# A change to a kernel

A Trainium2 kernel in raw Bass. Each change is traced through the code before it is run; then its result is given, and at the end why.

## The inputs

From the reference program:

~~~python
kernel_name = 'mk_gnn_resnorm_d2_gnn_r8_f70c3b'
~~~

The reference program's inputs, by name, type and shape:

~~~text
x: float32 [1250, 512]
src: int32 [21250]
dst: int32 [21250]
node_vec1: float32 [1250, 1]
L0_gnn_W1: float32 [512, 1024]
L0_gnn_b1: float32 [1024]
L0_gnn_W2: float32 [1024, 512]
L0_gnn_b2: float32 [512]
L0_gnn_eps: float32 [1]
L1_gnn_f_w1: float32 [64, 16]
L1_gnn_f_b1: float32 [16]
L1_gnn_f_w2: float32 [16, 16]
L1_gnn_f_b2: float32 [16]
L1_gnn_s1_w: float32 [4, 16, 512]
L1_gnn_s1_b: float32 [4, 512]
L1_gnn_b1_w: float32 [4, 16, 512]
L1_gnn_b1_b: float32 [4, 512]
L1_gnn_wq: float32 [4, 512, 512]
L1_gnn_bq: float32 [4, 512]
L1_gnn_wk: float32 [4, 512, 512]
L1_gnn_bk: float32 [4, 512]
L1_gnn_wv: float32 [4, 512, 512]
L1_gnn_bv: float32 [4, 512]
L1_gnn_wo: float32 [4, 512, 512]
L1_gnn_bo: float32 [4, 512]
L1_gnn_s2_w: float32 [4, 16, 512]
L1_gnn_s2_b: float32 [4, 512]
L1_gnn_b2_w: float32 [4, 16, 512]
L1_gnn_b2_b: float32 [4, 512]
L1_gnn_m_w1: float32 [4, 512, 512]
L1_gnn_m_b1: float32 [4, 512]
L1_gnn_m_w2: float32 [4, 512, 512]
L1_gnn_m_b2: float32 [4, 512]
~~~

## The kernel

This version passes the check below. Parts that the changes do not touch are left out, as marked.

~~~python
from contextlib import ExitStack
import numpy as np
import concourse.bass as bass
from concourse import mybir
ALU = mybir.AluOpType
ACT = mybir.ActivationFunctionType
AX = mybir.AxisListType
F32 = mybir.dt.float32
F32R = mybir.dt.float32r
BF16 = mybir.dt.bfloat16
F16 = mybir.dt.float16
I32 = mybir.dt.int32
P = 128
N = 1250
D = 512
E = 21250
H1 = 1024
L = 4
H = 4
KD = D // P
NT = -(-N // P)
# ... lines 22 to 28 stand in the diff
EPS = 1e-5
BANK = 512
ROUND = 12582912.0
TWO_PI = (6.28125, 0.0019353071693331003, 1.0253131677018246e-11)
GROUPS = [(0, 512), (512, 512), (1024, N - 1024)]
TILES_OF = [range(0, 4), range(4, 8), range(8, NT)]
NG = NT // 2
UNITS = [(g, h, s) for g in range(NG) for h in range(H) for s in range(2)]
# ... lines 37 to 49 stand in the diff
    for i in range(NT + 1 + late):
        if i < NT:
            jobs.append((product, i, 0))
        if norm0 and 1 <= i <= NT:
            jobs.append(("N0", i - 1, 0))
        if i >= 1 + late:
            jobs += [("FS", i - 1 - late, 0), ("FB", i - 1 - late, 0)]
        if i == 4:
            jobs.append(("W", weights, 0))
        if i >= 3 + late:
            jobs.append(("T", i - 3 - late, 0))
    jobs += [(dense, m, 0) for m in range(KD)]
# ... lines 62 to 70 stand in the diff
    for t in range(2, NT):
        jobs.insert(jobs.index(("WO", t - 2, 0)), ("OS", t, 0))
    return after(jobs, ("M1", 1, 1), ("W", "M2", 0))
def qkv_jobs(product, norm0=False):
    jobs = turned_and_dense(product, "Q", "Q", norm0)
    jobs = after(jobs, ("Q", 1, 1), ("W", "K", 0))
    jobs += [("K", m, g) for g in range(3) for m in range(KD)]
    jobs = after(jobs, ("K", KD - 1, 1), ("W", "V", 0))
    jobs += [("V", t, 0) for t in range(NT)]
    for gh in range(2):
        jobs = after(jobs, ("V", 2 + gh, 0), ("QP", gh, 0))
# ... lines 82 to 84 left out
class Counts:
    def __init__(self, jobs, before=None):
        self.jobs, self.products, self.before = jobs, [], before
        first = before.next_bank if before else 0
        self.made, self.act_out, self.dve_out, self.bank = {}, {}, {}, {}
        made, act, dve = before.end if before else (0, 0, 0)
        for kind, a, b in jobs:
# ... lines 92 to 102 left out
        self.end = (made, act, dve)
# ... lines 104 to 112 left out
        self.made, self.act, self.dve, self.block = made, act, dve, block
def gnn_kernel(nc, x_in, src, dst, noise, W1, b1, W2, b2, eps0, f_w1, f_b1, f_w2, f_b2, s1_w, s1_b,
               b1_w, b1_b, wq, bq, wk, bk, wv, bv, wo, bo, s2_w, s2_b, b2_w, b2_b, m_w1, m_b1,
               m_w2, m_b2, out):
    l0 = Counts(l0_jobs())
    qkv0 = Counts(qkv_jobs("Y", norm0=True), l0)
    wo_m1 = Counts(wo_m1_jobs())
    m2_qkv = Counts(qkv_jobs("M2"), wo_m1)
    m2_last = Counts(m2_last_jobs(), wo_m1)
# ... lines 122 to 134 left out
    last = now(L - 1)
# ... lines 136 to 145 left out
    with ExitStack() as ctx:
        def sb(name, shape, dt=F32):
            return ctx.enter_context(nc.sbuf_tensor(name, shape, dt))
        def sem(name):
            return ctx.enter_context(nc.semaphore(name))
        ident = sb("ident", [P, P])
        ones = sb("ones", [P, P])
        rep = sb("rep", [P, P])
        stat6 = sb("stat6", [P, NT, 6])
        mv = sb("mv", [P, NT, 2])
        rstd = sb("rstd", [P, NT])
# ... lines 157 to 159 left out
        edge = sb("edge", [ET, 2, NEP])
        eps1 = sb("eps1", [P, 1])
        table = sb("table", [1, 3, NT], I32)
        col_bias = sb("col_bias", [P, 3, KD])
        l0_bias = sb("l0_bias", [P, H1 // P])
        f_bias = sb("f_bias", [16, 2])
        SLAB = [("x", 20480), ("cond", 5120), ("q", 20480), ("kh", 40960), ("v", 20480), ("yp", 40960), ("q_parts", 4096),
                ("w", 32768), ("y", 6144), ("film", 4096), ("film_raw", 4096), ("row_bias", 6144)]
        base = -(-nc.sbuf_base // 32) * 32
# ... lines 169 to 173 left out
        def at(part, plus, name, shape, dt=F32):
            return nc.alloc_sbuf_tensor_at(name, shape, dt, offset=offset[part] + plus)
        x = at("x", 0, "x", [P, NT, D])
        cond = at("cond", 0, "cond", [96, N], F32R)
        q = at("q", 0, "q", [P, KD, N])
        kh = at("kh", 0, "kh", [P, 2, KD, NP], F32R)
# ... lines 180 to 185 left out
        w = at("w", 0, "w", [P, 2, 2, KD, D], F32R)
        w_raw = at("w", 0, "w_raw", [P, 2, 2, KD, D])
        s = at("w", 16384, "s", [P, 2, NP])
        y = at("y", 0, "y", [P, 3, D])
        film = at("film", 0, "film", [96, 2 * D], F32R)
        film_raw = at("film_raw", 0, "film_raw_t", [96, 2 * D])
# ... lines 192 to 217 stand in the diff
        idx_in, x_in_s, small_in, noise_in = sem("idx_in"), sem("x_loaded"), sem("small_in"), sem("noise_in")
        w1_in, w2_in, b2_in = sem("w1_in"), sem("w2_in"), sem("b2_in")
# ... lines 220 to 228 stand in the diff
            sem("stats_made"), sem("mean_var_ready"), sem("rstd_ready"), sem("ve"), sem("bias_added"))
        l0_twice, l0_ready = sem("x_twice"), sem("l0_normed")
        mask_ln, mask_dve, mask_ready, mask_saved = sem("mask_ln"), sem("mask_dve"), sem("mask_ready"), [sem(f"mask_saved_{n}") for n in range(2)]
        mask_in = [sem(f"mask_in_{n}") for n in range(5)]
        padded, tails_clear = sem("padding_cleared"), sem("tails_clear")
        w_in = [sem("w_in_first"), sem("w_in_second")]
        w_high, w_ready = sem("w_high"), sem("w_ready")
        bqk_in, mb1_in, film_in = sem("bq_bk_in"), sem("m_b1_in"), sem("film_in")
        bv_in, bo_in, mb2_in = sem("bv_in"), sem("bo_in"), sem("m_b2_in")
        film_hi, film_ready = sem("film_high"), sem("film_ready")
        q_high, q_ready = sem("q_high"), sem("q_ready")
        o_high, o_ready = sem("o_high"), sem("o_ready")
        h_high, h_ready = sem("h_high"), sem("h_ready")
        scored, masked, negm_s, exp_done = sem("scored"), sem("masked"), sem("neg_max"), sem("exp_done")
        den_s, rep_ready = sem("denominator"), sem("reciprocal_spread")
        turned, pT_out, summed, head_out = sem("turned"), sem("weights_out"), sem("summed"), sem("head_out")
        x1_saved, x1_in, added, y_out, out_s = sem("x1_saved"), sem("x1_in"), sem("x1_added"), sem("y_out"), sem("out_written")
        passed = sem("passed_waits")
        block = ctx.enter_context(nc.Block())
        @block.sync
        def _(sp):
            for a, ind in enumerate((src, dst)):
# ... lines 251 to 257 stand in the diff
            sp.dma_start(f_bias[:, 1:2], f_b2.rearrange("(p o) -> p o", o=1)).then_inc(small_in, 16)
            sp.dma_start(eps1[:], eps0.rearrange("(o n) -> o n", o=1).broadcast_to([P, 1])).then_inc(small_in, 16)
            sp.dma_start(l0_bias[:], b1.rearrange("(m p) -> p m", p=P), allow_slow_non_contiguous=True).then_inc(small_in, 16)
            sp.dma_start(x[:, 0:NT - 1, :], x_in[0:(NT - 1) * P].rearrange("(t p) d -> p t d", p=P)).then_inc(x_in_s, 16)
            sp.dma_start(x[0:rows(NT - 1), NT - 1, :], x_in[(NT - 1) * P:N]).then_inc(x_in_s, 16)
# ... lines 263 to 278 left out
            load_col(0, bq, 0, bqk_in)
            load_col(1, bk, 0, bqk_in)
            load_col(2, m_b1, 0, mb1_in)
            load_row(0, bv, 0, bv_in)
            load_row(1, bo, 0, bo_in)
# ... lines 284 to 289 stand in the diff
            load_w("Q", wq, 0)
            sp.wait_ge(l0_twice, 2 * NT)
            load_row(2, m_b2, 0, mb2_in)
            for t in range(NT):
                sp.wait_ge(l0_ready, t + 1)
                sp.dma_start(x_first[t * P:t * P + rows(t)], x[0:rows(t), t, :]).then_inc(x1_saved, 16)
            load_w("K", wk, 0)
            def load_mask(t):
                sp.dma_start(masks[MASK_PLACE[t]][:], mask_dram[t]).then_inc(mask_in[MASK_PLACE[t]], 16)
            def attention_loads(jl, c, i):
                sp.wait_ge(made, c.made + jl.made["Q", KD - 1, 2])
                load_w("V", wv, i)
                load_mask(0)
# ... lines 303 to 310 stand in the diff
                sp.wait_ge(film_ready, 2 * i + 1)
                load_film(i, s2_w, s2_b, b2_w, b2_b)
                sp.wait_ge(made, c.made)
                for t in range(2, NT):
                    if t >= 5:
                        old = max(n for n in range(t) if MASK_PLACE[n] == MASK_PLACE[t])
                        sp.wait_ge(masked, i * U + UNITS.index((old // 2, H - 1, old % 2)) + 1)
# ... lines 318 to 330 left out
                if more:
# ... lines 332 to 334 left out
                    sp.wait_ge(h_ready, (i + 1) * 3 * KD)
                    load_row(2, m_b2, i + 1, mb2_in)
                    load_col(2, m_b1, i + 1, mb1_in)
                    sp.wait_ge(made, c.made + m2_qkv.made["M2", NT - 1, 0])
                    load_w("K", wk, i + 1)
                    attention_loads(m2_qkv, c, i + 1)
# ... lines 341 to 347 stand in the diff
            for t in range(NT):
                sp.wait_ge(y_out, t + 1)
                sp.dma_start(out[t * P:t * P + rows(t)], x[0:rows(t), t, :]).then_inc(out_s, 16)
            sp.wait_ge(out_s, 16 * NT)
        @block.gpsimd
# ... lines 353 to 361 stand in the diff
            nc.gpsimd.iota(iota_n[:], [[1, NP]], base=0, channel_multiplier=0,
                           allow_small_or_imprecise_dtypes=True).then_inc(consts, 1)
            nc.gpsimd.iota(tl_i32[:], [[1, NE]], base=0, channel_multiplier=0).then_inc(consts, 1)
            nc.gpsimd.iota(rep[0:32, 0:1].bitcast(I32), [[0, 1]], base=1, channel_multiplier=1).then_inc(consts, 1)
            def rstd_of(t, n):
                R = rows(t)
                pool.wait_ge(mv_ready, n + 1)
                pool.sem_inc(passed)
# ... lines 370 to 380 stand in the diff
                nc.gpsimd.tensor_copy(film[:], film_raw[:]).then_inc(film_hi, 1)
                pool.wait_ge(film_hi, n + 1)
                nc.gpsimd.tensor_tensor(film[64:96, :], film_raw[64:96, :], film[64:96, :].bitcast(F32),
                                        ALU.subtract).then_inc(film_ready, 1)
                pool.wait_ge(film_ready, n + 1)
            pool.wait_ge(made, l0.made["NB", KD - 1, 2])
            pool.wait_ge(x_in_s, 32)
            pool.wait_ge(b2_in, 16)
            for t in range(NT):
                xt = x[0:rows(t), t, :]
# ... lines 391 to 396 stand in the diff
                    rstd_of(t, y_stats(t))
                if t >= 1:
                    rstd_of(t - 1, n0_stats(t - 1))
            def add_bias(t, jl, c, row):
                R = rows(t)
                pool.wait_ge(dve_out, c.dve + jl.dve_out["FS", t, 0])
                nc.gpsimd.tensor_tensor(x[0:R, t, :], x[0:R, t, :], row_bias[0:R, row, :], ALU.add).then_inc(biased, 1)
# ... lines 404 to 435 left out
            with pool.Fori(0, L - 1) as i:
                pool_block(now(i, pool), True)
            pool_block(last, False)
            for t in range(NT):
# ... lines 440 to 456 stand in the diff
                nc.scalar.copy(xT[:, :, t * P:t * P + R],
                               ps[:, l0.bank["XT", t, 0], :].rearrange("p (k r) -> p k r", r=P)[:, :, 0:R]).then_inc(act_out, 1)
            for t in range(NT):
# ... lines 460 to 465 stand in the diff
                    act.wait_ge(mask_ready, NT)
                act.wait_ge(made, l0.made[kind, a, b])
                c0, cn = GROUPS[b]
                nc.scalar.activation(hidden[:, a, c0:c0 + cn], ps[:, l0.bank[kind, a, b], 0:cn], ACT.Relu,
                                     bias=l0_bias[:, a:a + 1]).then_inc(act_out, 1)
# ... lines 471 to 478 left out
            def products(jl, c, norm):
                for kind, a, b in jl.jobs:
# ... lines 481 to 492 left out
                    elif kind in ON_SCALAR:
                        act.wait_ge(made, c.made + jl.made[kind, a, b])
                        bank = ps[:, jl.bank[kind, a, b], :]
# ... lines 496 to 499 left out
                        elif kind == "K":
                            c0, cn = GROUPS[b]
                            if (a, b) == (0, 0):
                                act.wait_ge(bqk_in, c.block * 32 + 64)
                            nc.scalar.activation(kh[:, 0, a, c0:c0 + cn], bank[:, 0:cn], ACT.Identity,
                                                 bias=col_bias[:, 1, a:a + 1]).then_inc(act_out, 1)
                        else:
# ... lines 507 to 512 left out
                            nc.scalar.activation(relu_out[:, n % 2, 0:cn], bank[:, 0:cn], ACT.Relu,
                                                 bias=col_bias[:, 2, a:a + 1]).then_inc(act_out, 1)
# ... lines 515 to 547 left out
            products(wo_m1, last, 2 * L - 1)
        @block.vector
        def _(dve):
            step = [0]
            def chain(ins):
                step[0] += 1
# ... lines 554 to 573 stand in the diff
                nc.vector.tensor_copy(idx_f[0:NE - P, 2 * a + 1, :], idx_rows[0:NE - P, 2 * a + 1, :]).then_inc(tiles_s, 1)
            dve.wait_ge(tiles_s, 4)
            for a, R in ((0, P), (1, NE - P)):
                nc.vector.tensor_reduce(span[0:R, 2 * a:2 * a + 1], idx_f[0:R, 2 + a, :], AX.X, ALU.min).then_inc(tiles_s, 1)
# ... lines 578 to 584 stand in the diff
            dve.wait_ge(tiles_s, 12)
            for j in range(NT):
                nc.vector.tensor_scalar(rel[:, 0, j, :], tl[:, 1, :], float(j * P), None, ALU.is_ge)
                chain(nc.vector.tensor_scalar(rel[:, 1, j, :], tl[:, 0, :], float((j + 1) * P), None, ALU.is_lt))
            chain(nc.vector.tensor_tensor(rel[:, 0], rel[:, 0], rel[:, 1], ALU.mult))
            tiles_b = tl_iota[:].rearrange("p (o t) -> p o t", o=1).broadcast_to([1, NT, NE])
# ... lines 591 to 597 left out
            chain(nc.vector.scalar_tensor_tensor(bounds[:, 0, :], bounds[:, 1, :], -1.0, bounds[:, 0, :], ALU.add, ALU.min))
            chain(nc.vector.tensor_tensor(bounds[:, 1, :], bounds[:, 1, :], bounds[:, 0, :], ALU.subtract))
            chain(nc.vector.tensor_scalar(bounds[:, 1, :], bounds[:, 1, :], 0.25, 0.375, ALU.mult, ALU.add))
            chain(nc.vector.tensor_scalar(bounds[:, 1, :], bounds[:, 1, :], ROUND, ROUND, ALU.add, ALU.subtract))
            chain(nc.vector.memset(bounds[:, 2, 0:1], 0.0))
# ... lines 603 to 646 stand in the diff
                dve.wait_ge(stat_s, n + 1)
                dve.sem_inc(passed)
# ... lines 649 to 655 stand in the diff
                nc.vector.tensor_scalar(mask_out[:, t % 2, :], counts[:, t, :], 0.5, NOTHING, ALU.is_lt,
                                        ALU.mult).then_inc(mask_dve, 1)
                dve.wait_ge(mask_dve, 2 * t + 2)
# ... lines 659 to 677 stand in the diff
                wd = rows(2 * g) + rows(2 * g + 1)
                dve.wait_ge(q_high, i * GH + gh + 1)
                nc.vector.tensor_tensor(q_parts[:, gh % 2, 1, 0:wd], q[:, h, g * 2 * P:g * 2 * P + wd],
                                        q_parts[:, gh % 2, 0, 0:wd].bitcast(F32), ALU.subtract).then_inc(q_ready, 1)
            def products(jl, c, norm):
                before = (norm + 1) * NT
                for kind, a, b in jl.jobs:
# ... lines 685 to 707 left out
                    if kind == "M1":
                        c0, cn = GROUPS[b]
# ... lines 710 to 722 left out
                    bank = ps[:, jl.bank[kind, a, b], :]
                    mine = c.dve + jl.dve_out[kind, a, b]
# ... lines 725 to 729 left out
                    elif kind == "Q":
                        c0, cn = GROUPS[b]
# ... lines 732 to 735 left out
                    elif kind == "K":
                        c0, cn = GROUPS[b]
# ... lines 738 to 745 left out
                    elif kind == "Y":
                        dve.wait_ge(l0_twice, 2 * a + 2)
                        nc.vector.tensor_tensor(x[0:R, a, :], bank[0:R, :], x[0:R, a, :], ALU.add).then_inc(dve_out, 1)
                        dve.wait_ge(dve_out, mine)
                        stats(a, y_stats(a))
                    else:
                        second = kind == "M2"
# ... lines 753 to 760 stand in the diff
                dve.wait_ge(made, c.made + jl.made["FS", a, 0])
                if a >= 3:
                    dve.wait_ge(made, c.made + jl.made["T", a - 3, 0])
                nc.vector.scalar_tensor_tensor(y[0:R, a % 3, :], x[0:R, a, :], mv[0:R, a, 0:1],
                                               ps[0:R, jl.bank["FS", a, 0], :], ALU.subtract, ALU.mult).then_inc(dve_out, 1)
                dve.wait_ge(dve_out, c.dve + jl.dve_out["FS", a, 0])
                dve.wait_ge(made, c.made + jl.made["FB", a, 0])
                nc.vector.scalar_tensor_tensor(y[0:R, a % 3, :], y[0:R, a % 3, :], rstd[0:R, a:a + 1],
                                               ps[0:R, jl.bank["FB", a, 0], :], ALU.mult, ALU.add).then_inc(dve_out, 1)
            def attention(c):
# ... lines 771 to 789 left out
                for u, (g, h, k) in enumerate(UNITS):
# ... lines 791 to 812 left out
                    if u == U // 2:
                        p = w_place("WO")
                        dve.wait_ge(w_high, w_index("WO", i) + 1)
                        nc.vector.tensor_tensor(w[:, p, 1, :, :], w_raw[:, p, 1, :, :], w[:, p, 0, :, :].bitcast(F32),
                                                ALU.subtract).then_inc(w_ready, 1)
            products(qkv0, zero_now, 0)
            with dve.Fori(0, L - 1) as i:
                c = now(i, dve)
                attention(c)
                products(wo_m1, c, 2 * i + 1)
                products(m2_qkv, c, 2 * i + 2)
# ... lines 824 to 844 stand in the diff
                nc.tensor.transpose(ps[0:ET, a, P:NE], idx_f[0:NE - P, 2 * a + 1, :], ident[0:NE - P, 0:NE - P])
            for a in range(2):
# ... lines 847 to 880 stand in the diff
                if old in its.dve_out:
                    pe.wait_ge(dve_out, c.dve + its.dve_out[old])
                elif old is not None:
# ... lines 884 to 889 stand in the diff
                    for k in range(KD):
                        mine = nc.tensor.transpose(bank[:, k * P:k * P + R], x[0:R, a, k * P:(k + 1) * P], ident[0:R, 0:R])
                elif kind == "NB":
                    c0, cn = GROUPS[b]
                    for k in range(NT):
# ... lines 895 to 900 stand in the diff
                        pe.wait_ge(w1_in, 16)
                        pe.wait_ge(dve_out, l0.dve_out["NB", KD - 1, b])
                    for k in range(KD):
                        mine = mm(bank[:, 0:cn], w1_l0[:, k, a * P:(a + 1) * P], q[:, k, c0:c0 + cn],
                                  start=(k == 0), stop=(k == KD - 1))
                mine.then_inc(made, 1)
            PARTS = ((1, 0), (0, 1), (0, 0))
            def three_passes(to, left, right, first=True, final=True):
                for n, (a, b) in enumerate(PARTS):
                    mine = mm(to, left(a), right(b), start=first and n == 0, stop=final and n == 2)
                return mine
            def products(jl, c, norm):
                for kind, a, b in jl.jobs:
                    if kind in STEPS:
                        continue
                    bank = bank_of(jl, (kind, a, b), c)
                    if kind in ("FS", "FB"):
# ... lines 918 to 923 stand in the diff
                        R = rows(a)
                        if a == 0:
                            pe.wait_ge(w2_in, 16)
                        pe.wait_ge(act_out, l0.act_out["H", H1 // P - 1, min(a // 4, 2)])
                        for k in range(H1 // P):
                            mine = mm(bank[0:R, :], hidden[:, k, a * P:a * P + R], w2_l0[:, k, :], start=(k == 0),
                                      stop=(k == H1 // P - 1))
                    elif kind == "T":
                        R = rows(a)
                        pe.wait_ge(dve_out, c.dve + jl.dve_out["FB", a, 0])
                        for k in range(KD):
                            mine = nc.tensor.transpose(bank[:, k * P:k * P + R], y[0:R, a % 3, k * P:(k + 1) * P],
                                                       ident[0:R, 0:R])
                    elif kind in ("Q", "K", "M1"):
                        c0, cn = GROUPS[b]
# ... lines 939 to 943 left out
                        for k in range(KD):
                            mine = three_passes(bank[:, 0:cn], lambda n: w[:, p, n, k, a * P:(a + 1) * P],
                                                lambda n: yT[:, n, k, c0:c0 + cn], k == 0, k == KD - 1)
                    else:
# ... lines 948 to 956 left out
                        for k in range(KD):
                            mine = three_passes(bank[0:R, :], lambda n: left[:, n, k, a * P:a * P + R],
# ... lines 959 to 1036 left out
~~~

## The check

Each version is built for the chip and then run in the instruction-level simulator with its race detector on. The run must end, and the outputs must be finite and agree with the reference within bounds. A version can fail by a data race, a semaphore race, a deadlock, NaN or inf, wrong values, a read of memory that it has not written, or a refusal by the build. The simulator fills memory that was never written with NaN and refuses most reads of bytes that still belong to an earlier tile.

## Change 1, to the kernel above

~~~diff
--- before.py
+++ after.py
@@ -22,7 +22,7 @@
 NP = NT * P
 ET = 125
 NE = E // ET
-BATCH = 2
+HOT = 4
 NEP = 2 * NE + 4
 NOTHING = -1e30
 LOWEST = -1e29
@@ -37,13 +37,21 @@
 def rows(t):
     return min(P, N - t * P)
 ON_SCALAR = ("XT", "H", "M1", "T", "K")
-ON_VECTOR = ("NB", "Y", "WO", "FS", "FB", "T", "M2", "Q", "K", "V")
-STEPS = ("W", "OS", "QP", "N0")
+ON_VECTOR = ("NB", "C1", "C2", "Y", "WO", "FS", "FB", "T", "M2", "Q", "K", "V")
+STEPS = ("W", "OS", "QP", "N0", "SIN", "EXP")
 MASK_PLACE = (0, 1, 2, 3, 4, 0, 2, 3, 4, 0)
+def after(jobs, job, step):
+    n = jobs.index(job) + 1
+    return jobs[:n] + [step] + jobs[n:]
 def l0_jobs():
     jobs = [("XT", t, 0) for t in range(NT)]
     jobs += [("NB", m, g) for g in range(3) for m in range(KD)]
     jobs += [("H", m, g) for g in range(3) for m in range(H1 // P)]
+    for job, step in ((("H", 6, 1), "C2"), (("H", 1, 1), "C1")):
+        for g in (2, 1, 0):
+            jobs = after(jobs, job, (step, g, 0))
+    jobs = after(jobs, ("H", 7, 0), ("SIN", 0, 0))
+    jobs = after(jobs, ("H", 3, 1), ("EXP", 0, 0))
     return jobs
 def turned_and_dense(product, dense, weights, norm0=False):
     jobs, late = [], int(norm0)
@@ -62,9 +70,6 @@
     jobs += [("T", NT - 2, 0), ("T", NT - 1, 0)]
     jobs += [(dense, m, g) for g in (1, 2) for m in range(KD)]
     return jobs
-def after(jobs, job, step):
-    n = jobs.index(job) + 1
-    return jobs[:n] + [step] + jobs[n:]
 def wo_m1_jobs():
     jobs = turned_and_dense("WO", "M1", "M1")
     jobs = [("OS", t, 0) for t in range(2)] + jobs
@@ -192,26 +197,27 @@
         row_bias = at("row_bias", 0, "row_bias_t", [P, 3, D])
         relu_out = v[:, 0:2, :]
         counts = at("kh", 0, "counts", [P, NT, NP])
-        phase = at("kh", 0, "phase", [64, 2, N])
+        phase = at("yp", 20480, "phase", [64, 2, N])
         xT = at("yp", 0, "xT", [P, KD, N])
         mask_out = at("yp", 20480, "mask_out", [P, 2, NP])
         mask_log = at("yp", 30720, "mask_log", [P, 2, NP])
         hidden = at("kh", 0, "hidden", [P, H1 // P, N])
         w1_l0 = at("w", 16384, "w1_l0", [P, KD, H1])
         w2_l0 = at("w", 0, "w2_l0", [P, H1 // P, D])
-        x1 = at("kh", 0, "x1", [P, NT, D])
+        x1 = at("v", 0, "x1", [P, NT, D])
         iota_n = at("yp", 0, "iota_n", [P, NP], F16)
-        hot = at("yp", 2560, "hot", [P, 2 * BATCH, NP + P], BF16)
-        zero = at("yp", 13824, "zero", [1, BANK], BF16)
+        hot = at("yp", 2560, "hot", [P, HOT, NP], BF16)
+        hot_target = at("yp", 12800, "hot_target", [P, HOT, P], BF16)
+        distance = at("yp", 22656, "distance", [P, HOT, P], BF16)
         idx_rows = at("yp", 14848, "idx_rows", [P, 4, ET], I32)
         idx_f = at("yp", 16896, "idx_f", [P, 4, ET])
         span = at("yp", 18944, "span", [P, 4])
         tl = at("yp", 19008, "tl", [1, 2, NE])
         tl_iota = at("yp", 20480, "tl_iota", [1, NE])
         tl_i32 = at("yp", 21504, "tl_i32", [1, NE], I32)
-        bounds = at("yp", 22528, "bounds", [1, 3, NT])
+        bounds = at("yp", 24576, "bounds", [1, 3, NT])
         rel = at("v", 0, "rel_t", [1, 3, NT, NE])
-        emb = at("q", 0, "emb", [64, KD, N])
+        emb = at("v", 0, "emb", [64, KD, N])
         f_mats = at("film_raw", 0, "f_mats", [64, 32])
         ps = ctx.enter_context(nc.psum_tensor("ps", [P, 8, BANK], F32))
         ps_flat = ps[:].rearrange("p b c -> p (b c)")
@@ -220,9 +226,10 @@
         consts = sem("consts")
         idx_t, tiles_s = sem("idx_transposed"), sem("edge_tables")
         dv = sem("dve_step")
-        hot_ready, hot_used = sem("hot_ready"), sem("hot_used")
-        block_counted, counts_out = sem("block_counted"), sem("counts_out")
-        cond_mm, cond_dve, cond_act = sem("cond_mm"), sem("cond_dve"), sem("cond_act")
+        hot_ready, hot_used = sem("hot_sources_ready"), sem("hot_used")
+        distances, targets_ready = sem("distances"), sem("hot_targets_ready")
+        counts_out = sem("counts_out")
+        cond_dve, cond_act = sem("cond_dve"), sem("cond_act")
         made = sem("product_made")
         act_out, dve_out = sem("copied_by_scalar"), sem("copied_by_vector")
         stat_s, mv_ready, rstd_ready, ve_s, biased = (
@@ -251,7 +258,6 @@
                 r = ind.rearrange("(t e) -> t e", e=ET)
                 sp.dma_start(idx_rows[:, 2 * a, :], r[0:P]).then_inc(idx_in, 16)
                 sp.dma_start(idx_rows[0:NE - P, 2 * a + 1, :], r[P:NE]).then_inc(idx_in, 16)
-            sp.dma_start(phase[0:32, 0, :], noise.rearrange("n o -> o n").broadcast_to([32, N])).then_inc(noise_in, 16)
             sp.dma_start(f_mats[0:64, 0:16], f_w1[:, :]).then_inc(small_in, 16)
             sp.dma_start(f_mats[0:16, 16:32], f_w2[:, :]).then_inc(small_in, 16)
             sp.dma_start(f_bias[:, 0:1], f_b1.rearrange("(p o) -> p o", o=1)).then_inc(small_in, 16)
@@ -284,6 +290,9 @@
             for t in range(NT):
                 sp.wait_ge(mask_ready, t + 1)
                 sp.dma_start(mask_dram[t], mask_out[:, t % 2, :]).then_inc(mask_saved[t % 2], 16)
+            for n in range(2):
+                sp.wait_ge(mask_saved[n], 16 * NT // 2)
+            sp.dma_start(phase[0:32, 0, :], noise.rearrange("n o -> o n").broadcast_to([32, N])).then_inc(noise_in, 16)
             sp.wait_ge(padded, 2)
             load_film(0, s1_w, s1_b, b1_w, b1_b)
             sp.wait_ge(made, l0.end[0])
@@ -303,8 +312,6 @@
                 sp.wait_ge(made, c.made + jl.made["K", KD - 1, 2])
                 load_w("WO", wo, i)
                 load_mask(1)
-            for n in range(2):
-                sp.wait_ge(mask_saved[n], 16 * NT // 2)
             attention_loads(qkv0, zero_now, 0)
             def block_loads(c, more):
                 i = c.block
@@ -341,7 +348,7 @@
             with sp.Fori(0, L - 1) as i:
                 block_loads(now(i, sp), True)
             block_loads(last, False)
-            sp.wait_ge(made, last.made + m2_last.end[0])
+            sp.wait_ge(h_ready, L * 3 * KD)
             sp.wait_ge(x1_saved, 16 * NT)
             sp.dma_start(x1[:, 0:NT - 1, :], x_first[0:(NT - 1) * P].rearrange("(t p) d -> p t d", p=P)).then_inc(x1_in, 16)
             sp.dma_start(x1[0:rows(NT - 1), NT - 1, :], x_first[(NT - 1) * P:N]).then_inc(x1_in, 16)
@@ -353,9 +360,9 @@
         def _(pool):
             nc.gpsimd.memset(ident[:], 0.0).then_inc(consts, 1)
             nc.gpsimd.memset(ones[:], 1.0).then_inc(consts, 1)
-            nc.gpsimd.memset(zero[:], 0.0).then_inc(consts, 1)
             nc.gpsimd.memset(half[:], -0.5).then_inc(consts, 1)
-            nc.gpsimd.memset(edge[:], -1.0).then_inc(consts, 1)
+            nc.gpsimd.memset(edge[:, 0, :], -1.0).then_inc(consts, 1)
+            nc.gpsimd.memset(edge[:, 1, :], 1.0).then_inc(consts, 1)
             pool.wait_ge(consts, 5)
             nc.gpsimd.affine_select(out=ident[:], in_=ident[:], compare_op=ALU.not_equal, fill=1.0, base=0,
                                     pattern=[[-1, P]], channel_multiplier=1).then_inc(consts, 1)
@@ -370,11 +377,6 @@
                 nc.gpsimd.tensor_scalar(ve[0:R, t:t + 1], mv[0:R, t, 1:2], EPS, None, ALU.add).then_inc(ve_s, 1)
                 pool.wait_ge(ve_s, n + 1)
                 nc.gpsimd.tensor_tensor(rstd[0:R, t:t + 1], ve[0:R, t:t + 1], half[0:R, :], ALU.pow).then_inc(rstd_ready, 1)
-            pool.wait_ge(cond_mm, 6)
-            nc.gpsimd.memset(film_raw[:], 0.0).then_inc(padded, 1)
-            pool.wait_ge(padded, 1)
-            nc.gpsimd.affine_select(out=film_raw[0:32, 0:D], in_=film_raw[0:32, 0:D], compare_op=ALU.not_equal, fill=1.0,
-                                    base=-17, pattern=[[0, D]], channel_multiplier=1).then_inc(padded, 1)
             def split_film(n):
                 pool.wait_ge(film_in, (n + 1) * 12 * 16)
                 pool.sem_inc(passed)
@@ -391,6 +393,11 @@
                 nc.gpsimd.tensor_tensor(xt, xt, xt, ALU.add).then_inc(l0_twice, 1)
                 pool.wait_ge(l0_twice, 2 * t + 1)
                 nc.gpsimd.tensor_tensor(xt, xt, row_bias[0:rows(t), 2, :], ALU.add).then_inc(l0_twice, 1)
+            pool.wait_ge(made, l0.made["C2", 2, 0])
+            nc.gpsimd.memset(film_raw[:], 0.0).then_inc(padded, 1)
+            pool.wait_ge(padded, 1)
+            nc.gpsimd.affine_select(out=film_raw[0:32, 0:D], in_=film_raw[0:32, 0:D], compare_op=ALU.not_equal, fill=1.0,
+                                    base=-17, pattern=[[0, D]], channel_multiplier=1).then_inc(padded, 1)
             split_film(0)
             for t in range(NT + 1):
                 if t < NT:
@@ -440,17 +447,37 @@
                 rstd_of(t, (2 * L + 1) * NT + t)
         @block.scalar
         def _(act):
-            act.wait_ge(cond_dve, 2)
-            nc.scalar.activation(phase[0:32, 0, :], emb[0:32, 0, :], ACT.Sin).then_inc(cond_act, 1)
-            nc.scalar.activation(phase[32:64, 0, :], emb[0:32, 1, :], ACT.Sin).then_inc(cond_act, 1)
-            act.wait_ge(cond_dve, 3)
-            nc.scalar.activation(emb[0:16, 1, :], emb[0:16, 0, :], ACT.Exp, scale=-1.0).then_inc(cond_act, 1)
-            cps = ps_flat[:, 0:NP].rearrange("p (i d) -> p i d", d=P)
-            act.sem_inc(counts_out)
-            act.wait_ge(cond_mm, 3)
-            with act.Fori(0, NT) as j:
-                act.wait_ge(block_counted, j + 1)
-                nc.scalar.copy(counts[:, :, bass.ds(j * P, P)], cps).then_inc(counts_out, 1)
+            act.wait_ge(tiles_s, 13)
+            cps = [ps_flat[:, BANK * 3 * n:BANK * 3 * n + NP].rearrange("p (i d) -> p i d", d=P) for n in range(2)]
+            def hot_targets(j):
+                first = act.value_load(table[0:1, 0, bass.ds(j, 1)], min_val=0, max_val=NE - 1)
+                quads = act.value_load(table[0:1, 1, bass.ds(j, 1)], min_val=1, max_val=NE // 4 + 1)
+                before = act.value_load(table[0:1, 2, bass.ds(j, 1)], min_val=0, max_val=NT * (NE // 4 + 1))
+                block_start = act.snap(j * P)
+                with act.Fori(0, quads) as k:
+                    t = act.snap(first + k * HOT)
+                    n = act.snap((before + k) * HOT)
+                    for m in range(HOT):
+                        if m % 2 == 0:
+                            act.wait_ge(hot_used, n + m + 2)
+                        nc.scalar.activation(distance[0:ET, m, :], iota_n[0:ET, bass.ds(block_start, P)], ACT.Square,
+                                             bias=edge[:, 1, bass.ds(t + m, 1)]).then_inc(distances, 1)
+                        if m % 2 == 1:
+                            act.wait_ge(distances, n + m + 1)
+                            nc.scalar.activation(hot_target[0:ET, m - 1:m + 1, :], distance[0:ET, m - 1:m + 1, :], ACT.Relu,
+                                                 scale=-1.0, bias=ones[0:ET, 0:1]).then_inc(targets_ready, 1)
+                return before, quads
+            def counts_leave(j, place, quads_done):
+                act.wait_ge(hot_used, quads_done * HOT + HOT)
+                nc.scalar.copy(counts[:, :, bass.ds(j * P, P)], cps[place]).then_inc(counts_out, 1)
+            hot_targets(0)
+            with act.Fori(0, NT // 2 - 1) as jj:
+                for place in range(2):
+                    before, _ = hot_targets(jj * 2 + 1 + place)
+                    counts_leave(jj * 2 + place, place, before)
+            before, quads = hot_targets(NT - 1)
+            counts_leave(NT - 2, 0, before)
+            counts_leave(NT - 1, 1, before + quads)
             for t in range(NT):
                 R = rows(t)
                 act.wait_ge(made, l0.made["XT", t, 0])
@@ -460,6 +487,13 @@
                 act.wait_ge(mask_dve, 2 * t + 1)
                 nc.scalar.activation(mask_log[:, t % 2, :], mask_log[:, t % 2, :], ACT.Ln).then_inc(mask_ln, 1)
             for kind, a, b in l0.jobs:
+                if kind == "SIN":
+                    act.wait_ge(cond_dve, 2)
+                    nc.scalar.activation(phase[0:32, 0, :], emb[0:32, 0, :], ACT.Sin).then_inc(cond_act, 1)
+                    nc.scalar.activation(phase[32:64, 0, :], emb[0:32, 1, :], ACT.Sin).then_inc(cond_act, 1)
+                if kind == "EXP":
+                    act.wait_ge(cond_dve, 3)
+                    nc.scalar.activation(emb[0:16, 1, :], emb[0:16, 0, :], ACT.Exp, scale=-1.0).then_inc(cond_act, 1)
                 if kind != "H":
                     continue
                 if (a, b) == (0, 0):
@@ -554,20 +588,6 @@
                 ins.then_inc(dv, 1)
                 dve.wait_ge(dv, step[0])
             dve.wait_ge(consts, 9)
-            freq = rep[0:32, 1:2]
-            chain(nc.vector.tensor_copy(freq, rep[0:32, 0:1].bitcast(I32)))
-            chain(nc.vector.tensor_scalar(freq, freq, float(np.float32(2.0 * np.pi / 16)), None, ALU.mult))
-            dve.wait_ge(noise_in, 16)
-            ph, kk = phase[0:32, 0, :], phase[0:32, 1, :]
-            chain(nc.vector.tensor_scalar(ph, ph, freq, None, ALU.mult))
-            chain(nc.vector.tensor_scalar(kk, ph, float(1.0 / (2.0 * np.pi)), ROUND, ALU.mult, ALU.add))
-            chain(nc.vector.tensor_scalar(kk, kk, ROUND, None, ALU.subtract))
-            for part in TWO_PI:
-                chain(nc.vector.scalar_tensor_tensor(ph, kk, -part, ph, ALU.mult, ALU.add))
-            nc.vector.tensor_scalar(emb[0:32, 0, :], ph, 3.1415925, -3.1415925, ALU.min, ALU.max).then_inc(cond_dve, 1)
-            dve.wait_ge(cond_dve, 1)
-            chain(nc.vector.scalar_tensor_tensor(kk, emb[0:32, 0, :], -1.0, emb[0:32, 0, :], ALU.mult, ALU.max))
-            nc.vector.tensor_scalar(emb[0:32, 1, :], kk, -1.0, float(np.pi / 2), ALU.mult, ALU.add).then_inc(cond_dve, 1)
             dve.wait_ge(idx_in, 64)
             for a in range(2):
                 nc.vector.tensor_copy(idx_f[:, 2 * a, :], idx_rows[:, 2 * a, :]).then_inc(tiles_s, 1)
@@ -578,7 +598,7 @@
                 nc.vector.tensor_reduce(span[0:R, 2 * a + 1:2 * a + 2], idx_f[0:R, 2 + a, :], AX.X, ALU.max).then_inc(tiles_s, 1)
             dve.wait_ge(idx_t, 1)
             nc.vector.tensor_copy(edge[:, 0, 0:NE], ps[0:ET, 0, 0:NE]).then_inc(tiles_s, 1)
-            nc.vector.tensor_copy(edge[:, 1, 0:NE], ps[0:ET, 1, 0:NE]).then_inc(tiles_s, 1)
+            nc.vector.tensor_scalar(edge[:, 1, 0:NE], ps[0:ET, 1, 0:NE], -1.0, None, ALU.mult).then_inc(tiles_s, 1)
             for a in range(2):
                 nc.vector.tensor_copy(tl[:, a, :], ps[0:1, 2 + a, 0:NE]).then_inc(tiles_s, 1)
             chain(nc.vector.tensor_copy(tl_iota[:], tl_i32[:]))
@@ -603,44 +623,21 @@
             for j in range(1, NT):
                 chain(nc.vector.tensor_tensor(bounds[:, 2, j:j + 1], bounds[:, 2, j - 1:j], bounds[:, 1, j - 1:j], ALU.add))
             nc.vector.tensor_copy(table[:], bounds[:]).then_inc(tiles_s, 1)
-            dve.wait_ge(cond_mm, 3)
             dve.wait_ge(small_in, 16 * 6)
-            dve.wait_ge(cond_act, 2)
-            nc.vector.tensor_scalar(emb[0:16, 0, :], ps_flat[0:16, 4 * BANK:4 * BANK + N], f_bias[:, 0:1], None,
-                                    ALU.add).then_inc(cond_dve, 1)
-            dve.wait_ge(cond_act, 3)
-            chain(nc.vector.tensor_scalar(emb[0:16, 1, :], emb[0:16, 1, :], 1.0, None, ALU.add))
-            chain(nc.vector.reciprocal(emb[0:16, 1, :], emb[0:16, 1, :]))
-            nc.vector.tensor_tensor(emb[0:16, 2, :], emb[0:16, 0, :], emb[0:16, 1, :], ALU.mult).then_inc(cond_dve, 1)
-            chain(nc.vector.memset(emb[0:32, 3, :], 1.0))
-            dve.wait_ge(cond_mm, 6)
-            chain(nc.vector.tensor_scalar(emb[0:16, 3, :], ps_flat[0:16, 4 * BANK:4 * BANK + N], f_bias[:, 1:2], None, ALU.add))
-            nc.vector.tensor_copy(cond[0:32, :], emb[0:32, 3, :]).then_inc(cond_dve, 1)
-            dve.wait_ge(cond_dve, 5)
-            nc.vector.tensor_copy(cond[64:96, :], emb[0:32, 3, :]).then_inc(cond_dve, 1)
-            nc.vector.tensor_tensor(cond[32:64, :], emb[0:32, 3, :], cond[0:32, :].bitcast(F32),
-                                    ALU.subtract).then_inc(cond_dve, 1)
-            dve.wait_ge(cond_dve, 7)
             chain(nc.vector.tensor_scalar(eps1[:], eps1[:], 1.0, None, ALU.add))
             dve.wait_ge(tiles_s, 13)
-            dve.sem_inc(hot_used, 2)
+            dve.sem_inc(hot_used, HOT)
             with dve.Fori(0, NT) as j:
                 first = dve.value_load(table[0:1, 0, bass.ds(j, 1)], min_val=0, max_val=NE - 1)
                 quads = dve.value_load(table[0:1, 1, bass.ds(j, 1)], min_val=1, max_val=NE // 4 + 1)
                 before = dve.value_load(table[0:1, 2, bass.ds(j, 1)], min_val=0, max_val=NT * (NE // 4 + 1))
-                block_start = dve.snap(j * P)
                 with dve.Fori(0, quads) as k:
-                    t = dve.snap(first + k * 4)
-                    n = dve.snap((before + k) * 2)
-                    for m in range(2 * BATCH):
-                        if m % BATCH == 0:
-                            dve.wait_ge(hot_used, n + m // BATCH + 1)
-                        nc.vector.tensor_scalar(hot[0:ET, m, 0:NP], iota_n[0:ET], edge[:, 0, bass.ds(t + m, 1)], None,
-                                                ALU.is_equal)
-                        ins = nc.vector.tensor_scalar(hot[0:ET, m, NP:NP + P], iota_n[0:ET, bass.ds(block_start, P)],
-                                                      edge[:, 1, bass.ds(t + m, 1)], None, ALU.is_equal)
-                        if m % BATCH == BATCH - 1:
-                            ins.then_inc(hot_ready, 1)
+                    t = dve.snap(first + k * HOT)
+                    n = dve.snap((before + k) * HOT)
+                    for m in range(HOT):
+                        dve.wait_ge(hot_used, n + m + 1)
+                        nc.vector.tensor_scalar(hot[0:ET, m, :], iota_n[0:ET], edge[:, 0, bass.ds(t + m, 1)], None,
+                                                ALU.is_equal).then_inc(hot_ready, 1)
             def stats(t, n):
                 R = rows(t)
                 nc.vector.bn_stats(stat6[0:R, t, :], x[0:R, t, :]).then_inc(stat_s, 1)
@@ -649,7 +646,7 @@
                 nc.vector.bn_aggr(mv[0:R, t, :], stat6[0:R, t, :]).then_inc(mv_ready, 1)
             def mask_tile(t):
                 if t == 0:
-                    dve.wait_ge(counts_out, NT + 1)
+                    dve.wait_ge(counts_out, NT + 2)
                 if t >= 2:
                     dve.wait_ge(mask_saved[t % 2], 16 * (t // 2))
                 nc.vector.tensor_scalar(mask_log[:, t % 2, :], counts[:, t, :], 1.0, None, ALU.max).then_inc(mask_dve, 1)
@@ -659,19 +656,63 @@
                 dve.wait_ge(mask_ln, t + 1)
                 nc.vector.tensor_tensor(mask_out[:, t % 2, :], mask_out[:, t % 2, :], mask_log[:, t % 2, :],
                                         ALU.add).then_inc(mask_ready, 1)
+            def noise_phases():
+                freq = rep[0:32, 1:2]
+                chain(nc.vector.tensor_copy(freq, rep[0:32, 0:1].bitcast(I32)))
+                chain(nc.vector.tensor_scalar(freq, freq, float(np.float32(2.0 * np.pi / 16)), None, ALU.mult))
+                dve.wait_ge(noise_in, 16)
+                dve.wait_ge(made, l0.made["NB", KD - 1, 2])
+                ph, kk = phase[0:32, 0, :], phase[0:32, 1, :]
+                chain(nc.vector.tensor_scalar(ph, ph, freq, None, ALU.mult))
+                chain(nc.vector.tensor_scalar(kk, ph, float(1.0 / (2.0 * np.pi)), ROUND, ALU.mult, ALU.add))
+                chain(nc.vector.tensor_scalar(kk, kk, ROUND, None, ALU.subtract))
+                for part in TWO_PI:
+                    chain(nc.vector.scalar_tensor_tensor(ph, kk, -part, ph, ALU.mult, ALU.add))
+                nc.vector.tensor_scalar(emb[0:32, 0, :], ph, 3.1415925, -3.1415925, ALU.min, ALU.max).then_inc(cond_dve, 1)
+                dve.wait_ge(cond_dve, 1)
+                chain(nc.vector.scalar_tensor_tensor(kk, emb[0:32, 0, :], -1.0, emb[0:32, 0, :], ALU.mult, ALU.max))
+                nc.vector.tensor_scalar(emb[0:32, 1, :], kk, -1.0, float(np.pi / 2), ALU.mult, ALU.add).then_inc(cond_dve, 1)
+            def silu():
+                dve.wait_ge(dve_out, l0.dve_out["C1", 2, 0])
+                dve.sem_inc(cond_dve, 1)
+                dve.wait_ge(cond_act, 3)
+                chain(nc.vector.tensor_scalar(emb[0:16, 1, :], emb[0:16, 1, :], 1.0, None, ALU.add))
+                chain(nc.vector.reciprocal(emb[0:16, 1, :], emb[0:16, 1, :]))
+                nc.vector.tensor_tensor(emb[0:16, 2, :], emb[0:16, 0, :], emb[0:16, 1, :], ALU.mult).then_inc(cond_dve, 1)
+                chain(nc.vector.memset(emb[0:32, 3, :], 1.0))
+            def condition_parts():
+                dve.wait_ge(dve_out, l0.dve_out["C2", 2, 0])
+                nc.vector.tensor_copy(cond[0:32, :], emb[0:32, 3, :]).then_inc(cond_dve, 1)
+                dve.wait_ge(cond_dve, 5)
+                nc.vector.tensor_copy(cond[64:96, :], emb[0:32, 3, :]).then_inc(cond_dve, 1)
+                nc.vector.tensor_tensor(cond[32:64, :], emb[0:32, 3, :], cond[0:32, :].bitcast(F32),
+                                        ALU.subtract).then_inc(cond_dve, 1)
+                dve.wait_ge(cond_dve, 7)
             for kind, a, b in l0.jobs:
                 if kind not in ON_VECTOR:
                     continue
+                if kind == "NB" and b * KD + a < NT:
+                    mask_tile(b * KD + a)
+                c0, cn = GROUPS[b if kind == "NB" else a]
+                if (kind, a, b) == ("C1", 0, 0):
+                    noise_phases()
+                dve.wait_ge(made, l0.made[kind, a, b])
+                bank = ps[:, l0.bank[kind, a, b], :]
                 if kind == "NB":
-                    if b * KD + a < NT:
-                        mask_tile(b * KD + a)
-                    dve.wait_ge(made, l0.made[kind, a, b])
-                    bank = ps[:, l0.bank[kind, a, b], :]
                     if (a, b) == (0, 0):
                         dve.wait_ge(act_out, l0.act_out["XT", NT - 1, 0])
-                    c0, cn = GROUPS[b]
                     nc.vector.scalar_tensor_tensor(q[:, a, c0:c0 + cn], xT[:, a, c0:c0 + cn], eps1[:, 0:1],
                                                    bank[:, 0:cn], ALU.mult, ALU.add).then_inc(dve_out, 1)
+                elif kind == "C1":
+                    nc.vector.tensor_scalar(emb[0:16, 0, c0:c0 + cn], bank[0:16, 0:cn], f_bias[:, 0:1], None,
+                                            ALU.add).then_inc(dve_out, 1)
+                    if a == 2:
+                        silu()
+                else:
+                    nc.vector.tensor_scalar(emb[0:16, 3, c0:c0 + cn], bank[0:16, 0:cn], f_bias[:, 1:2], None,
+                                            ALU.add).then_inc(dve_out, 1)
+                    if a == 2:
+                        condition_parts()
             nc.vector.memset(v[:, NT - 1, :], 0.0).then_inc(tails_clear, 1)
             def q_part(gh, i):
                 g, h = gh // H, gh % H
@@ -753,8 +794,19 @@
                         dve.wait_ge(biased, (2 * c.block + second) * NT + a + 1)
                         nc.vector.tensor_tensor(x[0:R, a, :], bank[0:R, :], x[0:R, a, :], ALU.add).then_inc(dve_out, 1)
                         dve.wait_ge(dve_out, mine)
-                        if jl is not m2_last:
-                            stats(a, (2 * c.block + 2 + second) * NT + a)
+                        if jl is m2_last:
+                            if a == 0:
+                                dve.wait_ge(x1_in, 32)
+                            nc.vector.tensor_tensor(x[0:R, a, :], x[0:R, a, :], x1[0:R, a, :], ALU.add).then_inc(added, 1)
+                            dve.wait_ge(added, a + 1)
+                        stats(a, (2 * c.block + 2 + second) * NT + a)
+                        if jl is m2_last and a >= 1:
+                            last_norm(a - 1)
+            def last_norm(t):
+                R = rows(t)
+                dve.wait_ge(rstd_ready, (2 * L + 1) * NT + t + 1)
+                nc.vector.tensor_scalar(x[0:R, t, :], x[0:R, t, :], mv[0:R, t, 0:1], rstd[0:R, t:t + 1],
+                                        ALU.subtract, ALU.mult).then_inc(y_out, 1)
             def norm_tile(jl, c, n, a):
                 R = rows(a)
                 dve.wait_ge(rstd_ready, n + 1)
@@ -824,21 +876,11 @@
             attention(last)
             products(wo_m1, last, 2 * L - 1)
             products(m2_last, last, 2 * L)
-            dve.wait_ge(x1_in, 32)
-            for t in range(NT):
-                R = rows(t)
-                nc.vector.tensor_tensor(x[0:R, t, :], x[0:R, t, :], x1[0:R, t, :], ALU.add).then_inc(added, 1)
-                dve.wait_ge(added, t + 1)
-                stats(t, (2 * L + 1) * NT + t)
-            for t in range(NT):
-                R = rows(t)
-                dve.wait_ge(rstd_ready, (2 * L + 1) * NT + t + 1)
-                nc.vector.tensor_scalar(x[0:R, t, :], x[0:R, t, :], mv[0:R, t, 0:1], rstd[0:R, t:t + 1],
-                                        ALU.subtract, ALU.mult).then_inc(y_out, 1)
+            last_norm(NT - 1)
         @block.tensor
         def _(pe):
             mm = nc.tensor.matmul
-            pe.wait_ge(consts, 6)
+            pe.wait_ge(consts, 7)
             pe.wait_ge(tiles_s, 8)
             for a in range(2):
                 nc.tensor.transpose(ps[0:ET, a, 0:P], idx_f[:, 2 * a, :], ident[:])
@@ -847,34 +889,29 @@
                 nc.tensor.transpose(ps[0:1, 2 + a, 0:P], span[:, a:a + 1], ident[:])
                 mine = nc.tensor.transpose(ps[0:1, 2 + a, P:NE], span[0:NE - P, 2 + a:3 + a], ident[0:NE - P, 0:NE - P])
             mine.then_inc(idx_t, 1)
-            pe.wait_ge(cond_act, 2)
-            pe.wait_ge(small_in, 16 * 6)
-            for g, (c0, cn) in enumerate(GROUPS):
-                mm(ps[0:16, 4 + g, 0:cn], f_mats[0:64, 0:16], phase[0:64, 0, c0:c0 + cn], start=True, stop=True).then_inc(cond_mm, 1)
-            pe.wait_ge(cond_dve, 4)
-            for g, (c0, cn) in enumerate(GROUPS):
-                mm(ps[0:16, 4 + g, 0:cn], f_mats[0:16, 16:32], emb[0:16, 2, c0:c0 + cn], start=True, stop=True).then_inc(cond_mm, 1)
             pe.wait_ge(tiles_s, 13)
-            with pe.Fori(0, NT) as j:
+            def count_block(j, place):
                 quads = pe.value_load(table[0:1, 1, bass.ds(j, 1)], min_val=1, max_val=NE // 4 + 1)
                 before = pe.value_load(table[0:1, 2, bass.ds(j, 1)], min_val=0, max_val=NT * (NE // 4 + 1))
                 pe.wait_ge(counts_out, j + 1)
-                for b in range(3):
-                    mm(ps[:, b, :], zero[:, 0:P], zero[:, 0:BANK], start=True, stop=False, skip_group_check=True)
-                with pe.Fori(0, quads) as k:
-                    n = pe.snap((before + k) * 2)
-                    for m in range(2 * BATCH):
-                        if m % BATCH == 0:
-                            pe.wait_ge(hot_ready, n + m // BATCH + 1)
+                def quad(n, pairs, first):
+                    for m in range(HOT):
+                        pe.wait_ge(hot_ready, n + m + 1)
+                        if m % 2 == 0:
+                            pe.wait_ge(targets_ready, pairs + m // 2 + 1)
                         for i in range(NT):
-                            mine = mm(ps_flat[:, i * P:(i + 1) * P], hot[0:ET, m, i * P:(i + 1) * P],
-                                      hot[0:ET, m, NP:NP + P], start=False, stop=False, skip_group_check=True)
-                        if m % BATCH == BATCH - 1:
-                            mine.then_inc(hot_used, 1)
-                for b in range(3):
-                    mine = mm(ps[:, b, :], zero[:, 0:P], zero[:, 0:BANK], start=False, stop=True, skip_group_check=True)
-                mine.then_inc(block_counted, 1)
-            pe.wait_ge(counts_out, NT + 1)
+                            c0 = place * 3 * BANK + i * P
+                            mine = mm(ps_flat[:, c0:c0 + P], hot[0:ET, m, i * P:(i + 1) * P], hot_target[0:ET, m, :],
+                                      start=first and m == 0 and i % 4 == 0, stop=True, skip_group_check=True)
+                        mine.then_inc(hot_used, 1)
+                quad(pe.snap(before * HOT), pe.snap(before * 2), True)
+                with pe.Fori(1, quads) as k:
+                    quad(pe.snap((before + k) * HOT), pe.snap((before + k) * 2), False)
+            pe.sem_inc(counts_out, 2)
+            with pe.Fori(0, NT // 2) as jj:
+                count_block(jj * 2, 0)
+                count_block(jj * 2 + 1, 1)
+            pe.wait_ge(counts_out, NT + 2)
             pe.wait_ge(x_in_s, 32)
             def bank_of(jl, key, c):
                 old, its = jl.eight_before(jl.products.index(key))
@@ -884,6 +921,8 @@
                     pe.wait_ge(act_out, c.act + its.act_out[old])
                 return ps[:, jl.bank[key], :]
             for kind, a, b in l0.jobs:
+                if kind in STEPS:
+                    continue
                 bank = bank_of(l0, (kind, a, b), zero_now)
                 if kind == "XT":
                     R = rows(a)
@@ -895,6 +934,15 @@
                         R = rows(k)
                         mine = mm(bank[:, 0:cn], x[0:R, k, a * P:(a + 1) * P], counts[0:R, k, c0:c0 + cn],
                                   start=(k == 0), stop=(k == NT - 1))
+                elif kind == "C1":
+                    pe.wait_ge(cond_act, 2)
+                    pe.wait_ge(small_in, 16 * 6)
+                    c0, cn = GROUPS[a]
+                    mine = mm(bank[0:16, 0:cn], f_mats[0:64, 0:16], phase[0:64, 0, c0:c0 + cn], start=True, stop=True)
+                elif kind == "C2":
+                    pe.wait_ge(cond_dve, 4)
+                    c0, cn = GROUPS[a]
+                    mine = mm(bank[0:16, 0:cn], f_mats[0:16, 16:32], emb[0:16, 2, c0:c0 + cn], start=True, stop=True)
                 elif kind == "H":
                     c0, cn = GROUPS[b]
                     if a == 0:
@@ -918,6 +966,8 @@
                         R = rows(a)
                         if a == 0 and kind == "FS":
                             pe.wait_ge(film_ready, norm + 1)
+                            if jl is qkv0:
+                                pe.wait_ge(cond_dve, 7)
                         c0 = 0 if kind == "FS" else D
                         mine = mm(bank[0:R, :], cond[:, a * P:a * P + R], film[:, c0:c0 + D], start=True, stop=True)
                     elif kind == "Y":
~~~

### Trace

1. Hunks in order.
- Constants: BATCH=2 becomes HOT=4. Job lists: C1, C2 (vector evacuated), SIN and EXP (steps) join `l0_jobs`; `after` moves up.
- Layout: phase to yp+20480, x1 and emb to v, hot split into hot/hot_target/distance, bounds to yp+24576, zero removed.
- Semaphores: hot_ready/hot_used recounted; distances, targets_ready new; block_counted, cond_mm removed.
- SP: noise load after the mask saves; mask_saved waits move up; x1 load waits on h_ready.
- Pool: edge memset in two; film_raw clear moves behind C2.
- ACT: builds targets, copies counts from two PSUM places; SIN/EXP inside the H list.
- DVE: edge[1] negated; only sources built; noise, silu and condition code moved; last residual and norm fused into M2.
- PE: wait 7; C1/C2 as products; counting in banks 0-2 and 3-5; cond_dve wait at first FS.

2. Job order by hand. Inserting g=2,1,0 after one job leaves C 0,1,2. Result: H00..H70, SIN, H01, H11, C1 0-2, H21, H31, EXP, H41, H51, H61, C2 0-2, H71, H02... `after` is defined before use.

3. Bytes in yp. hot: 4*1280*2=10240, so 2560..12800. hot_target 12800..13824. idx_rows 14848..16848, idx_f to 18896, span 18944, tl 19008..20368, tl_iota 20480..21160, tl_i32 21504..22184, distance 22656..23680, bounds 24576..24696. All disjoint. phase is 10000 bytes, 20480..30480, over mask_out only (mask_log starts at 30720).

4. Does the noise DMA overwrite mask_out too early? SP waits `mask_saved[n]` at 16*10//2=80, five saves each, before the load. DVE then waits noise_in before writing phase. The later mask_dram reads lose nothing, since the same wait now sits earlier on SP. Closed.

5. emb in v, while counts (51200 bytes from kh) spills 10240 bytes into v if v follows kh, as the SLAB list orders them. Is counts still read? noise_phases waits `made >= l0.made["NB", KD - 1, 2]`, so PE is done with counts; the mask tiles run in the first ten NB entries, and their counts reads precede the waits `mask_dve, 2 * t + 2`. hidden is 40000 bytes, inside kh's 40960. The tail memset of v comes after `dve.wait_ge(cond_dve, 7)`. Ordered.

6. Semaphore counts in the counting loop. DVE adds 4 to hot_used. Source for quad 0, m=0..3 needs 1..4: pass. Quad 1 (n=4), m=0 needs 5: PE's first increment, which frees slot 0. ACT at m=0 needs n+2: 2, then 6 for quad 1, freeing slots 0 and 1; m=2 needs n+4. The Relu waits `distances, n + m + 1`, covering both Squares. PE needs hot_ready n+m+1 and targets_ready pairs+m//2+1; two target increments per quad against pairs=before*2. Agreed. PE's increments follow hot_ready, hence DVE's sem_inc, so the two incrementers are ordered. distance reuse: the old Relu raised targets_ready, PE then hot_used, which ACT awaits.

7. Can ACT and PE lock? ACT order: targets 0; targets 1, leave 0; targets 2, leave 1; ... jj=3 gives targets 7, leave 6, targets 8, leave 7; then targets 9, leave 8, leave 9. PE starts with `pe.sem_inc(counts_out, 2)`; block 0 needs 1, block 1 needs 2, block 2 needs 3, i.e. leave 0, which ACT issues before targets 2. Block 9 needs 10, i.e. leave 7, before targets 9. Final value 2+10=12=NT+2, matched by DVE and PE. leave j waits hot_used at quads_done*4+4, where `before` of block j+1 is the quads through j. No cycle.

8. PSUM. Place 1 starts at column 1536, bank 3; 1280 columns end in bank 5. ACT reads one place while PE writes the other: different banks. PE's earlier transposes in banks 0-3 were read by DVE before tiles_s 13. Without the zero matmuls, does accumulation start right? `start=first and m == 0 and i % 4 == 0`: i=0,4,8 clear the bits of a whole bank, and i=1..3 find clear bits and overwrite; the Trainium skill's PSUM page states that a first_mm clears its 2 KiB bank and that a matmul without it overwrites where the bit is clear. Later m add; the same page says last_mm changes nothing. The rest of k runs in `Fori(1, quads)`, with k=0 peeled, so totals match.

9. Target values. edge[1] = -target, padding +1. Square(iota - target) is 0 on a match, else at least 1; Relu(1-d) gives 1 or 0, bf16 rounding included. Padding: (iota+1)^2 >= 1 gives 0. Source padding stays -1. Largest index: 169+4*42+3=340 < 344. The bias is an fp32 [125,1] operand, the ranges are ET partitions: legal. ACT waits tiles_s 13, behind DVE's consts 9 (ident, ones, half, two edge memsets, affine_select, three iotas: 9). PE's 7 is met and covers ident at 6.

10. `act.snap(j * P)` receives plain 0 in `hot_targets(0)`. Would the builder refuse an int? No printed line decides it; it remains a small risk.

11. Condition chain. noise: cond_dve 1, 2; ACT Sin cond_act 2; PE C1 waits it. C1_0 has H20 eight earlier, already evacuated before SIN. DVE C1 writes emb 0 after both Sins. silu waits dve_out, sem_inc to 3; Exp, cond_act 3; product gives cond_dve 4; PE C2 waits 4. C2_0's bank was C1_0's, freed. The emb 3 memset is chained before C2 writes it. Then 5, 6, 7, and PE's first FS waits 7. ACT does not need H01 before Sin, so no cycle there.

12. film_raw holds f_mats until C2; pool waits `l0.made["C2", 2, 0]` before the memset. SP waits padded 2 only after issuing noise, so C2 does not depend on SP any more. Closed.

13. The tail. stats index (2(L-1)+2+1)*NT+a = (2L+1)*NT+a, pool's index. At a, last_norm(a-1) waits a rstd that pool makes after pool_block; its add_bias calls wait only FS, as far as printed. last_norm(9) follows the loop. x1 in v is written after h_ready L*12, when relu_out (v[:,0:2]) should have been split; the h_ready producer is left out, but block_loads uses the same count as the end of M1. x1_saved is awaited too, and x1_in 32 before the first add.

14. xT overwrites iota_n and hot: ACT copies follow made XT, after PE's counts_out 12, by which time every reader has signalled. Closed.

15. No fault stands. The riskiest new access is emb over the spilled end of counts, closed by `dve.wait_ge(made, l0.made["NB", KD - 1, 2])`. The remaining doubt is builder handling of new register expressions and unseen aliases of v. The forecast is a pass.

Verdict before the run: it passes the check (chance of passing: 80 in 100).

### Result

The version passed the check.

## Why change 1 passed

A near version failed with a data race:

~~~text
RaceCondition: Single-core race (core 0)
READ(cond_50) without proper synchronization with prior op WRITE(cond_50) which is DVE instruction #317, but this READ is only synchronized with DVE instructions through #316.
Prior Instruction I-2897 : DVE TensorCopy wait:S[copied_by_vector]>=18 out=[dt.float32r@cond_50_set:[[1250, 32], [1, 1250]]] in=[dt.float32@emb_90_set+3750:[[5000, 32], [1, 1250]]]  update:S[cond_dve]++1
[cut]
~~~

From that version to this one:

~~~diff
--- before.py
+++ after.py
@@ -903,5 +903,5 @@
                             c0 = place * 3 * BANK + i * P
                             mine = mm(ps_flat[:, c0:c0 + P], hot[0:ET, m, i * P:(i + 1) * P], hot_target[0:ET, m, :],
-                                      start=first and m == 0, stop=True, skip_group_check=True)
+                                      start=first and m == 0 and i % 4 == 0, stop=True, skip_group_check=True)
                         mine.then_inc(hot_used, 1)
                 quad(pe.snap(before * HOT), pe.snap(before * 2), True)
@@ -967,4 +967,6 @@
                         if a == 0 and kind == "FS":
                             pe.wait_ge(film_ready, norm + 1)
+                            if jl is qkv0:
+                                pe.wait_ge(cond_dve, 7)
                         c0 = 0 if kind == "FS" else D
                         mine = mm(bank[0:R, :], cond[:, a * P:a * P + R], film[:, c0:c0 + D], start=True, stop=True)
~~~

The easiest break is `cond`. `condition_parts` now writes it after the C2 products. The moved code puts it after the counting loop, so the `hot_ready` increments that used to follow `dve.wait_ge(cond_dve, 7)` on DVE and reach PE no longer cover the write.

At PE's first FS, `pe.wait_ge(film_ready, norm + 1)` covers only `film`. The added `if jl is qkv0:` with `pe.wait_ge(cond_dve, 7)` orders the read. Value 7 is reached only after all three writes to `cond`.

The near version lacks that wait. Its message names the pair: a read of `cond` against a DVE TensorCopy that waits `copied_by_vector>=18` (12 NB, 3 C1 and 3 C2 copies) and updates `cond_dve`. That is the write of `cond[0:32, :]` from `emb[0:32, 3, :]`. The reader was synchronized only through the instruction before it.

The other differing line, `start=first and m == 0 and i % 4 == 0`, answers a rule on the Trainium skill's PSUM page: a first_mm clears the written bits of its whole bank in the quadrants it writes. With a start at every i, the m=1 matmul would overwrite the m=0 partial of each slice but the last in its bank. The printed message of the near run reports only the race, so no run shown bears out that wrong result.

On a chip. No chip run of this version is shown, and a pass in the simulator leaves that open.

The trace in hindsight. The forecast was right. Step 11 decided it for `cond` ("PE's first FS waits 7") and step 8 for the start flag. Step 15 named `emb` over `counts` as the riskiest access, while the near version failed at `cond`, which step 11 had closed.

Step 3 is false in "over mask_out only": phase at 20480..30480 also covers tl_iota, tl_i32, distance and bounds, all dead by the time of the noise load.

Step 10 was an open doubt about `act.snap` of a plain 0; the pass settles that the builder takes it. Step 13 rested on left-out lines for the `h_ready` producer and for `add_bias` calls; the pass found no fault there.

To carry over. When a producer is moved behind a loop whose semaphore used to cover its consumer, look for a wait on the producer's own count at the first read. When a zeroing matmul is dropped for start flags and several accumulation groups are open at once in one PSUM bank and quadrant, check that of their matmuls only the first carries one.
